# Normalised block with routed feed-forward experts and linear attention over batches

A Trainium2 kernel in raw Bass, and a series of changes to it. Each change is traced through the code, then its result is given.

The kernel walks over `B` batch entries with `batches`: a prologue `first`, a `Fori` loop that takes two entries per trip, and two closing steps, with `x_sb`, `xn` and `xnT` held in two copies. The sync engine loads the weights once, loads each entry's `x` into the copy `q`, and stores the output in pairs of token tiles. GpSimd normalises the tokens and forms low-order remainders, ScalarE copies PSUM results and makes the high-order parts, VectorE does statistics, mixing, routing and masking, and the tensor engine does the matmuls and transposes. No framework adds waits: every order between engines comes from counted semaphores, such as `shift_ready`, `var_ready` and `prep`. The weight loads other than those of `w1` and `w2` share `weights_in`, and the vector engine passes their arrival on to the other engines through `prep`.

## The inputs

The reference program's inputs, by name, type and shape:

~~~text
L0_attn_x: float32 [8, 1024, 256]
L0_attn_Wqkv_w: float32 [768, 256]
L0_attn_Wqkv_b: float32 [768]
L0_attn_gn_w: float32 [256]
L0_attn_gn_b: float32 [256]
L0_attn_out_w: float32 [256, 256]
L0_attn_out_b: float32 [256]
L0_ffn_mix_kernel: float32 [3, 256]
L0_ffn_W1: float32 [9, 256, 64]
L0_ffn_b1: float32 [9, 64]
L0_ffn_W2: float32 [9, 64, 256]
L0_ffn_b2: float32 [9, 256]
L0_ffn_Wo1: float32 [256, 64]
L0_ffn_bo1: float32 [64]
L0_ffn_Wo2: float32 [64, 9]
L0_ffn_bo2: float32 [9]
L0_ffn_gamma: float32 [256]
L0_ffn_beta: float32 [256]
~~~

## The kernel

This version passes the check below. Parts that the changes do not touch are left out, as marked.

~~~python
from contextlib import ExitStack
import concourse.bass as bass
from concourse import mybir
ALU = mybir.AluOpType
ACT = mybir.ActivationFunctionType
F32 = mybir.dt.float32
F32R = mybir.dt.float32r
BF16 = mybir.dt.bfloat16
AX_X = mybir.AxisListType.X
EPS = 1e-5
P = 128
GROUP = 4
GROUPS = 2
PAIRS = 4
GT = GROUP * P
def block_kernel(nc, x, wqkv_t, wq, out_wt, w1, w2, wo2, b2, cols, rows, gamma, bo2, consts, experts, out):
    B, S, D = x.shape
    E = b2.shape[0]
    DM = wo2.shape[0]
    DC = D // P
    NJ = (E + 1) * DM // P
    LAST = NJ - 1
    RK = DM + E
# ... lines 24 to 28 left out
    with ctx:
        def sb(name, shape, dt=F32):
            return ctx.enter_context(nc.sbuf_tensor(name, shape, dt))
        def sem(name):
            return ctx.enter_context(nc.semaphore(name))
# ... lines 34 to 110 left out
        gn_scale = sb("gn_scale", [P, DC])
        gn_shift = sb("gn_shift", [P, DC])
        outw_scaled = sb("outw_scaled", [P, DC, D])
        attn_mat = sb("attn_mat", [P, DC, D])
        attn_row = sb("attn_row", [1, D])
        attn_row_hi = sb("attn_row_hi", [1, D], F32R)
        attn_row_lo = sb("attn_row_lo", [1, D], F32R)
        ps_t, ps_gram, ps_chain, ps_h0, ps_h1, ps_mask, ps_ffn, ps_attn = [
            ctx.enter_context(nc.psum_tensor(n, [P, 512], F32))
            for n in ("ps_t", "ps_gram", "ps_chain", "ps_h0", "ps_h1", "ps_mask", "ps_ffn", "ps_attn")]
        ps_h = [ps_h0, ps_h1]
        weights_in = sem("weights_in")
        w1_in, w2_in = sem("w1_in"), sem("w2_in")
        x_in = [[sem(f"x_in{q}{g}") for g in range(GROUPS)] for q in range(2)]
        prep = sem("prep")
        bias_prod = sem("bias_prod")
        w1_hi_made, w2_hi_made = sem("w1_hi_made"), sem("w2_hi_made")
        stats_chain = sem("stats_chain")
        var_ready = sem("var_ready")
        rstd_ready = sem("rstd_ready")
        shift_ready = sem("shift_ready")
        xn_ready = sem("xn_ready")
        t_ready = sem("t_ready")
        xnT_ready = sem("xnT_ready")
        gram_done = sem("gram_done")
        gram_read = sem("gram_read")
        center_ready = sem("center_ready")
        left_done = sem("left_done")
        xm_ready = sem("xm_ready")
        xm_hi_ready = sem("xm_hi_ready")
        xm_lo_ready = sem("xm_lo_ready")
        h_ready = sem("h_ready")
        router_hidden = sem("router_hidden")
        h_copied = sem("h_copied")
        scores_ready = sem("scores_ready")
        router_chain = sem("router_chain")
        onehot_ready = sem("onehot_ready")
        route_ready = sem("route_ready")
        route_copied = sem("route_copied")
        mask_ready = sem("mask_ready")
        masked = sem("masked")
        hm_hi_ready = sem("hm_hi_ready")
        hm_lo_ready = sem("hm_lo_ready")
        ffn_ready = sem("ffn_ready")
        z_done = sem("z_done")
        z_chain = sem("z_chain")
        z_var_ready = sem("z_var_ready")
        z_rstd_ready = sem("z_rstd_ready")
        attn_ready = sem("attn_ready")
        u_done = sem("u_done")
        out_ready = sem("out_ready")
        stored = [sem(f"stored{s}") for s in range(2)]
        tok_sum_ready = sem("tok_sum_ready")
        chain_pe = sem("chain_pe")
        chain_read = sem("chain_read")
        small_chain = sem("small_chain")
        head_var_ready = sem("head_var_ready")
        head_rstd_ready = sem("head_rstd_ready")
        scaled_ready = sem("scaled_ready")
        attn_row_ready = sem("attn_row_ready")
        ORDER = [LAST] + list(range(LAST))
        NSTAGE = 13
        WEIGHT_DMAS = 11
        def batches(eng, first, step):
            first(0, 0, 0)
            with eng.Fori(0, B // 2 - 1) as i:
                step(i * 2, 0, (i * 2 + 1, i))
                step(i * 2 + 1, 1, (i * 2 + 2, i + 1))
            step(B - 2, 0, (B - 1, B // 2 - 1))
            step(B - 1, 1, None)
        block = ctx.enter_context(nc.Block())
        @block.sync
        def _(sp):
            def load(nb, q, g):
                if not (isinstance(nb, int) and nb == 0) and g == 0:
                    sp.wait_ge(out_ready, PAIRS * (nb - 1))
                for half in range(2):
                    p = 2 * g + half
                    sp.dma_start(x_sb[q][:, 2 * p:2 * p + 2, :], x_dram[nb, p]).then_inc(x_in[q][g], 16)
            load(0, 0, 0)
            load(0, 0, 1)
            sp.dma_start(consts_sb[:, :], consts).then_inc(weights_in, 16)
            sp.dma_start(cols_sb[:, :], cols).then_inc(weights_in, 16)
            sp.dma_start(rows_sb[:, :], rows).then_inc(weights_in, 16)
            sp.dma_start(h_flat(h_sb)[:, 0:DC * NJ * P].rearrange("p (c n) -> p c n", c=DC),
                         w1.rearrange("(c p) n -> p c n", p=P)).then_inc(w1_in, 16)
            sp.dma_start(h_flat(hm)[:, 0:LAST * D].rearrange("p (j n) -> p j n", n=D),
                         w2[0:LAST * P, :].rearrange("(j p) n -> p j n", p=P)).then_inc(w2_in, 16)
            sp.dma_start(h_flat(hm)[0:DM, LAST * D:NJ * D], w2[LAST * P:E * DM, :]).then_inc(w2_in, 16)
            sp.dma_start(experts_sb[DM:RK, :], experts).then_inc(weights_in, 16)
            sp.dma_start(wo2_sb[DM:P, :], wo2).then_inc(weights_in, 16)
            sp.dma_start(b2_sb[DM:RK, :], b2).then_inc(weights_in, 16)
            sp.dma_start(bo2_sb[:, :], bo2).then_inc(weights_in, 16)
            sp.dma_start(gamma_sb[:, :], gamma).then_inc(weights_in, 16)
            sp.dma_start(wqkvT_sb[:, :, :], wqkv_t.rearrange("(c p) n -> p c n", p=P)).then_inc(weights_in, 16)
            sp.dma_start(wq_sb[:, :, :], wq.rearrange("(c p) n -> p c n", p=P)).then_inc(weights_in, 16)
            sp.dma_start(outwT_sb[:, :, :], out_wt.rearrange("(c p) n -> p c n", p=P)).then_inc(weights_in, 16)
            def first(nb, half, q):
                pass
            def store(b, q, p):
                sp.wait_ge(out_ready, PAIRS * b + p + 1)
                sp.dma_start(out_dram[b, p], out_sb[:, p % 2, :, :]).then_inc(stored[p % 2], 16)
            def step(b, q, nxt):
                if nxt:
                    load(nxt[0], 1 - q, 0)
                    load(nxt[0], 1 - q, 1)
                for p in range(PAIRS):
                    store(b, q, p)
            batches(sp, first, step)
            for s in range(2):
                sp.wait_ge(stored[s], 16 * 2 * B)
        @block.gpsimd
        def _(pool):
            pool.wait_ge(prep, 1)
            def normalise(nb, half, q, g):
                pool.wait_ge(var_ready, 2 * nb + g + 1)
                nc.gpsimd.tensor_tensor(x_rstd[:, g, :], x_var[:, g, :],
                                        minus_half.to_broadcast([P, GROUP]), ALU.pow).then_inc(rstd_ready, 1)
                pool.wait_ge(shift_ready, 2 * nb + g + 1)
                pool.nop(nofuse=True)
                for t in range(GROUP):
                    nc.gpsimd.tensor_scalar(xn[q][:, GROUP * g + t, :], x_sb[q][:, GROUP * g + t, :],
                                            x_rstd[:, g, t:t + 1], x_shift[:, g, t:t + 1],
                                            ALU.mult, ALU.add).then_inc(xn_ready, 1)
            def mixed_low(b, g):
                for c in range(DC):
                    pool.wait_ge(xm_hi_ready, 4 * b + 2 * g + c + 1)
                    nc.gpsimd.tensor_tensor(xm_lo[:, g, c, :], xm[:, g, c, :], xm_hi[:, g, c, :].bitcast(F32),
                                            ALU.subtract).then_inc(xm_lo_ready, 1)
            def hidden_low(b, g, k):
                j = ORDER[k]
                r = DM if j == LAST else P
                pool.wait_ge(hm_hi_ready, 10 * b + NJ * g + k + 1)
                nc.gpsimd.tensor_tensor(hm_lo[0:r, j, :], hm[0:r, j, :], hm_hi[0:r, j, :].bitcast(F32),
                                        ALU.subtract).then_inc(hm_lo_ready, 1)
            def z_pow(b, p):
                pool.wait_ge(z_var_ready, 4 * b + p + 1)
                nc.gpsimd.tensor_tensor(z_rstd[:, p, :], z_var[:, p, :], minus_half.to_broadcast([P, 2]),
                                        ALU.pow).then_inc(z_rstd_ready, 1)
            def final(b, q, p):
                pool.wait_ge(u_done, 4 * b + p + 1)
                nc.gpsimd.tensor_tensor(out_sb[:, p % 2, :, :], out_sb[:, p % 2, :, :],
                                        x_sb[q][:, 2 * p:2 * p + 2, :], ALU.add).then_inc(out_ready, 1)
            def first(nb, half, q):
                for g in range(GROUPS):
                    normalise(nb, half, q, g)
                mixed_low(nb, 0)
            def step(b, q, nxt):
                if nxt:
                    normalise(*nxt, 1 - q, 0)
                hidden_low(b, 0, 0)
                mixed_low(b, 1)
                for k in range(1, NJ):
                    hidden_low(b, 0, k)
                z_pow(b, 0)
                z_pow(b, 1)
                if nxt:
                    normalise(*nxt, 1 - q, 1)
                pool.wait_ge(head_var_ready, b + 1)
                nc.gpsimd.tensor_tensor(head_rstd[:, :], head_var[:, :], minus_half.to_broadcast([P, DC]),
                                        ALU.pow).then_inc(head_rstd_ready, 1)
                hidden_low(b, 1, 0)
                final(b, q, 0)
                for k in range(1, NJ):
                    hidden_low(b, 1, k)
                final(b, q, 1)
                if nxt:
                    mixed_low(nxt[0], 0)
                z_pow(b, 2)
                final(b, q, 2)
                z_pow(b, 3)
                final(b, q, 3)
            batches(pool, first, step)
        @block.scalar
        def _(act):
            act.wait_ge(w1_in, 16)
            nc.scalar.activation(w1_hi[:, :, :], h_flat(h_sb)[:, 0:DC * NJ * P].rearrange("p (c n) -> p c n", c=DC),
                                 ACT.Copy).then_inc(w1_hi_made, 1)
            act.wait_ge(w2_in, 32)
            nc.scalar.activation(w2_hi[:, 0:LAST, :], h_flat(hm)[:, 0:LAST * D].rearrange("p (j n) -> p j n", n=D),
                                 ACT.Copy)
            nc.scalar.activation(w2_hi[0:DM, LAST, :], h_flat(hm)[0:DM, LAST * D:NJ * D],
                                 ACT.Copy).then_inc(w2_hi_made, 1)
            act.wait_ge(prep, 4)
            def transposed(nb, q, g, c):
                act.wait_ge(t_ready, 4 * nb + 2 * g + c + 1)
                nc.scalar.activation(xnT[q][:, c, 1 + GT * g:1 + GT * (g + 1)], ps_t[:, :], ACT.Copy,
                                     accum_out=col_sum[q][:, c, g:g + 1]).then_inc(xnT_ready, 1)
            def center(b, q, g):
                act.wait_ge(xnT_ready, 4 * b + 4)
                for c in range(DC):
                    nc.scalar.activation(xm[:, g, c, :], xnT[q][:, c, 1 + GT * g:1 + GT * (g + 1)], ACT.Copy,
                                         scale=tap_col[:, 1, c:c + 1]).then_inc(center_ready, 1)
            def mixed_high(b, g):
                for c in range(DC):
                    act.wait_ge(xm_ready, 4 * b + 2 * g + c + 1)
                    nc.scalar.activation(xm_hi[:, g, c, :], xm[:, g, c, :], ACT.Copy).then_inc(xm_hi_ready, 1)
            def hidden(b, g, k):
                n = 10 * b + NJ * g + k
                act.wait_ge(h_ready, n + 1)
                src = ps_h[(NJ * g + k) % 2]
                if k == 0:
                    nc.scalar.activation(h_sb[DM:P, LAST, :], src[DM:P, :], ACT.Tanh,
                                         bias=bo1_col[DM:P, :]).then_inc(router_hidden, 1)
                    nc.scalar.activation(h_sb[0:DM, LAST, :], src[0:DM, :], ACT.Copy).then_inc(h_copied, 1)
                else:
                    nc.scalar.activation(h_sb[:, ORDER[k], :], src[:, :], ACT.Copy).then_inc(h_copied, 1)
            def route(b, g):
                act.wait_ge(route_ready, 2 * b + g + 1)
                nc.scalar.activation(hm_hi[DM:RK, LAST, :], ps_mask[DM:RK, :], ACT.Copy).then_inc(route_copied, 1)
            def hidden_high(b, g, k):
                j = ORDER[k]
                r = DM if j == LAST else P
                act.wait_ge(masked, 10 * b + NJ * g + k + 1)
                nc.scalar.activation(hm_hi[0:r, j, :], hm[0:r, j, :], ACT.Copy).then_inc(hm_hi_ready, 1)
            def read_stage(b, s, dst):
                act.wait_ge(chain_pe, NSTAGE * b + s + 1)
                nc.scalar.activation(dst, ps_chain[:, :].rearrange("p (c n) -> p c n", c=DC),
                                     ACT.Copy).then_inc(chain_read, 1)
            def read_gram(b):
                act.wait_ge(gram_done, b + 1)
                nc.scalar.activation(gram[:, 0, :], ps_gram[:, 0:D], ACT.Copy)
                nc.scalar.activation(gram[:, 1, P:D], ps_gram[:, D:D + P], ACT.Copy).then_inc(gram_read, 1)
            def first(nb, half, q):
                for g in range(GROUPS):
                    for c in range(DC):
                        transposed(nb, q, g, c)
                center(nb, q, 0)
                mixed_high(nb, 0)
# ... lines 340 to 358 left out
                hidden_high(b, 0, 3)
                read_stage(b, 6, map_[:, :, :])
                hidden_high(b, 0, 4)
                hidden(b, 1, 0)
                hidden(b, 1, 1)
                hidden(b, 1, 2)
                route(b, 1)
                read_stage(b, 11, attn_mat[:, :, :])
                hidden(b, 1, 3)
                hidden_high(b, 1, 0)
                hidden(b, 1, 4)
                hidden_high(b, 1, 1)
                if nxt:
                    transposed(nxt[0], 1 - q, 1, 0)
                hidden_high(b, 1, 2)
                if nxt:
                    transposed(nxt[0], 1 - q, 1, 1)
                hidden_high(b, 1, 3)
                hidden_high(b, 1, 4)
                if nxt:
                    center(nxt[0], 1 - q, 0)
                    mixed_high(nxt[0], 0)
            batches(act, first, step)
        @block.vector
        def _(dve):
            def link(ins, s, value):
                ins.then_inc(s, 1)
                dve.wait_ge(s, value)
            dve.wait_ge(weights_in, 16 * WEIGHT_DMAS)
            for q in range(2):
                for c in range(DC):
                    nc.vector.memset(xnT[q][:, c, 0:1], 0.0)
                    nc.vector.memset(xnT[q][:, c, S + 1:S + 2], 0.0)
            nc.vector.tensor_copy(ident_bf[:, :], ident)
            nc.vector.tensor_copy(spread[DM:RK, :], experts_sb[DM:RK, :])
            nc.vector.memset(ones_r[:, :].bitcast(F32), 1.0)
            for c in range(DC):
                nc.vector.tensor_copy(q_cols[:, c, 1:2], bq_col[:, c:c + 1])
            nc.vector.tensor_scalar(bk_tokens[:, :], bk_row, float(S), None, ALU.mult)
            nc.vector.tensor_tensor(row_bias[:, :], outb_row, beta_row, ALU.add)
            link(nc.vector.tensor_tensor(b1_blocks[:, :, :], path_of,
                                         b1_col.rearrange("p (j a) -> p j a", a=1).to_broadcast([P, NJ, E]),
                                         ALU.mult), prep, 1)
            dve.wait_ge(w1_hi_made, 1)
            link(nc.vector.tensor_tensor(w1_lo[:, :, :],
                                         h_flat(h_sb)[:, 0:DC * NJ * P].rearrange("p (c n) -> p c n", c=DC),
                                         w1_hi[:, :, :].bitcast(F32), ALU.subtract), prep, 2)
            dve.wait_ge(bias_prod, 1)
            link(nc.vector.tensor_tensor(path_bias[DM:RK, :], ps_chain[DM:RK, 0:D], b2_sb[DM:RK, :], ALU.add), prep, 3)
            dve.wait_ge(w2_hi_made, 1)
            nc.vector.tensor_tensor(w2_lo[:, 0:LAST, :], h_flat(hm)[:, 0:LAST * D].rearrange("p (j n) -> p j n", n=D),
                                    w2_hi[:, 0:LAST, :].bitcast(F32), ALU.subtract)
            nc.vector.tensor_tensor(w2_lo[0:DM, LAST, :], h_flat(hm)[0:DM, LAST * D:NJ * D],
                                    w2_hi[0:DM, LAST, :].bitcast(F32), ALU.subtract)
            link(nc.vector.tensor_copy(w2_hi[DM:RK, LAST, :], path_bias[DM:RK, :]), prep, 4)
            link(nc.vector.tensor_tensor(w2_lo[DM:RK, LAST, :], path_bias[DM:RK, :],
                                         w2_hi[DM:RK, LAST, :].bitcast(F32), ALU.subtract), prep, 5)
            def x_statistics(nb, half, q, g):
                dve.wait_ge(x_in[q][g], 32 * (half + 1))
                for t in range(GROUP):
                    last = nc.vector.bn_stats(x_stats[:, g, t, :], x_sb[q][:, GROUP * g + t, :])
                link(last, stats_chain, 4 * nb + 2 * g + 1)
                dve.nop(nofuse=True)
                for t in range(GROUP):
                    last = nc.vector.bn_aggr(x_mv[:, g, t, :], x_stats[:, g, t, :])
                link(last, stats_chain, 4 * nb + 2 * g + 2)
                nc.vector.tensor_scalar(x_var[:, g, :], x_mv[:, g, :, 1], EPS, None, ALU.add).then_inc(var_ready, 1)
                dve.wait_ge(rstd_ready, 2 * nb + g + 1)
                nc.vector.scalar_tensor_tensor(x_shift[:, g, :], x_mv[:, g, :, 0], -1.0, x_rstd[:, g, :],
                                               ALU.mult, ALU.mult).then_inc(shift_ready, 1)
            def mix(b, q, g):
                for c in range(DC):
                    n = 4 * b + 2 * g + c + 1
                    dve.wait_ge(center_ready, n)
                    link(nc.vector.scalar_tensor_tensor(xm[:, g, c, :], xnT[q][:, c, GT * g:GT * (g + 1)],
                                                        tap_col[:, 0, c:c + 1], xm[:, g, c, :],
                                                        ALU.mult, ALU.add), left_done, n)
                    nc.vector.scalar_tensor_tensor(xm[:, g, c, :], xnT[q][:, c, 2 + GT * g:2 + GT * (g + 1)],
                                                   tap_col[:, 2, c:c + 1], xm[:, g, c, :],
                                                   ALU.mult, ALU.add).then_inc(xm_ready, 1)
            def choose(b, g):
                n = 10 * b + 5 * g
                dve.wait_ge(scores_ready, 2 * b + g + 1)
                def over_paths(a):
                    return a.rearrange("p (t o) -> p t o", o=1).to_broadcast([P, GROUP, E])
                link(nc.vector.tensor_tensor(score[:, :, :], ps_mask[:, 0:GROUP * E].rearrange("p (t e) -> p t e", e=E),
                                             bo2_sb[:, :].rearrange("p (o e) -> p o e", o=1).to_broadcast([P, GROUP, E]),
                                             ALU.add), router_chain, n + 1)
                link(nc.vector.tensor_reduce(best[:, :], score[:, :, :], AX_X, ALU.max), router_chain, n + 2)
                link(nc.vector.tensor_tensor(tied[:, :, :], score[:, :, :], over_paths(best[:, :]), ALU.is_equal),
                     router_chain, n + 3)
                link(nc.vector.tensor_tensor(tied[:, :, :], tied[:, :, :],
                                             rank.rearrange("p (o e) -> p o e", o=1).to_broadcast([P, GROUP, E]),
                                             ALU.mult), router_chain, n + 4)
                link(nc.vector.tensor_reduce(best[:, :], tied[:, :, :], AX_X, ALU.max), router_chain, n + 5)
                nc.vector.tensor_tensor(onehot[:, :, :], tied[:, :, :], over_paths(best[:, :]),
                                        ALU.is_equal).then_inc(onehot_ready, 1)
            def mask(b, g, k):
                n = 10 * b + NJ * g + k + 1
                j = ORDER[k]
                r = DM if j == LAST else P
                dve.wait_ge(h_copied, n)
                dve.wait_ge(mask_ready, n)
                nc.vector.tensor_tensor(hm[0:r, j, :], h_sb[0:r, j, :], ps_mask[0:r, :], ALU.mult).then_inc(masked, 1)
            def z_statistics(b, q, p):
                n = 4 * b + p + 1
                dve.wait_ge(ffn_ready, n)
                link(nc.vector.tensor_tensor(z[:, p, :, :], ps_ffn[:, :].rearrange("p (t n) -> p t n", t=2),
                                             xn[q][:, 2 * p:2 * p + 2, :], ALU.add), z_done, n)
                for t in range(2):
                    last = nc.vector.bn_stats(z_stats[:, p, t, :], z[:, p, t, :])
                link(last, z_chain, 3 * n - 2)
                dve.nop(nofuse=True)
                for t in range(2):
                    last = nc.vector.bn_aggr(z_mv[:, p, t, :], z_stats[:, p, t, :])
                link(last, z_chain, 3 * n - 1)
                nc.vector.tensor_scalar(z_var[:, p, :], z_mv[:, p, :, 1], EPS, None, ALU.add).then_inc(z_var_ready, 1)
                for t in range(2):
                    last = nc.vector.scalar_tensor_tensor(z[:, p, t, :], z[:, p, t, :], z_mv[:, p, t, 0:1],
                                                          gamma_sb[:, :], ALU.subtract, ALU.mult)
                link(last, z_chain, 3 * n)
            def combine(b, p):
                n = 4 * b + p + 1
                dve.wait_ge(z_rstd_ready, n)
                dve.wait_ge(attn_ready, n)
                dve.wait_ge(stored[p % 2], 16 * (2 * b + p // 2))
                for t in range(2):
                    last = nc.vector.scalar_tensor_tensor(out_sb[:, p % 2, t, :], z[:, p, t, :], z_rstd[:, p, t:t + 1],
                                                          ps_attn[:, D * t:D * (t + 1)], ALU.mult, ALU.add)
                last.then_inc(u_done, 1)
            def stage(b, s):
                dve.wait_ge(chain_pe, NSTAGE * b + s + 1)
            def token_sum(b, q):
                dve.wait_ge(xnT_ready, 4 * b + 4)
                nc.vector.tensor_tensor(tok_sum[:, :], col_sum[q][:, :, 0], col_sum[q][:, :, 1],
                                        ALU.add).then_inc(tok_sum_ready, 1)
            def mean_query(b):
                stage(b, 0)
                nc.vector.tensor_copy(sum_row[:, 0, :], ps_chain[0:1, 0:D])
                nc.vector.tensor_scalar(sum_row[:, 1, :], ps_chain[0:1, 0:D], -1.0 / S, None, ALU.mult)
                nc.vector.scalar_tensor_tensor(q_cols[:, :, 0], ps_chain[:, D:D + DC], 1.0 / S, bq_col,
                                               ALU.mult, ALU.add).then_inc(chain_read, 1)
            def mean_key_value(b):
                stage(b, 1)
                nc.vector.tensor_tensor(k_row[:, :], ps_chain[0:1, 0:D], bk_tokens[:, :], ALU.add)
                nc.vector.scalar_tensor_tensor(v_row[:, :], ps_chain[0:1, D:DC2], 1.0 / S, bv_row,
                                               ALU.mult, ALU.add).then_inc(chain_read, 1)
            def mirror(b):
                stage(b, 2)
                nc.vector.tensor_copy(gram[:, 1, 0:P], ps_chain[:, 0:P]).then_inc(chain_read, 1)
            def head_blocks(b):
                stage(b, 4)
                nc.vector.tensor_tensor(kv[:, :, :], ps_chain[:, 0:DC * P].rearrange("p (c n) -> p c n", c=DC),
                                        head_mask.rearrange("p (o n) -> p o n", o=1).to_broadcast([P, DC, P]),
                                        ALU.mult).then_inc(chain_read, 1)
            def quadratic(b):
                stage(b, 7)
                nc.vector.tensor_tensor(quad[:, :, :], ps_chain[:, :].rearrange("p (c n) -> p c n", c=DC),
                                        map_[:, :, :], ALU.mult).then_inc(chain_read, 1)
            def feature_stats(b):
                stage(b, 8)
                nc.vector.tensor_copy(stat[:, :], ps_chain[:, 0:6]).then_inc(chain_read, 1)
            def spread_in_head(b):
                stage(b, 9)
                n = 4 * b
                nc.vector.tensor_copy(head_avg[:, :], ps_chain[:, 0:DC])
                link(nc.vector.tensor_tensor(dev[:, :], stat[:, 2:6:2], ps_chain[:, 0:DC], ALU.subtract),
                     small_chain, n + 1)
                link(nc.vector.tensor_tensor(dev[:, :], dev[:, :], dev[:, :], ALU.mult), small_chain, n + 2)
                nc.vector.scalar_tensor_tensor(second[:, :], stat[:, 0:DC], 1.0 / S, dev[:, :],
                                               ALU.mult, ALU.add).then_inc(chain_read, 1)
            def group_norm(b):
                stage(b, 10)
                nc.vector.tensor_scalar(head_var[:, :], ps_chain[:, 0:DC], EPS, None, ALU.add)\
                    .then_inc(head_var_ready, 1)
                dve.wait_ge(head_rstd_ready, b + 1)
                nc.vector.tensor_tensor(gn_shift[:, :], stat[:, 3:6:2], head_avg[:, :], ALU.subtract)
                link(nc.vector.tensor_tensor(gn_scale[:, :], head_rstd[:, :], gnw_col, ALU.mult),
# ... lines 537 to 544 left out
            def attention_row(b):
                stage(b, 12)
                nc.vector.tensor_tensor(attn_row[:, :], ps_chain[0:1, 0:D], row_bias[:, :], ALU.add)\
                    .then_inc(chain_read, 1)
                dve.wait_ge(chain_read, NSTAGE * (b + 1))
                link(nc.vector.tensor_copy(attn_row_hi[:, :], attn_row[:, :]), attn_row_ready, 2 * b + 1)
                nc.vector.tensor_tensor(attn_row_lo[:, :], attn_row[:, :], attn_row_hi[:, :].bitcast(F32),
                                        ALU.subtract).then_inc(attn_row_ready, 1)
            def first(nb, half, q):
                for g in range(GROUPS):
                    x_statistics(nb, half, q, g)
                mix(nb, q, 0)
            def step(b, q, nxt):
# ... lines 558 to 589 left out
                combine(b, 3)
            batches(dve, first, step)
        @block.tensor
        def _(pe):
# ... lines 594 to 601 left out
            def transposes(nb, q, g, c):
                pe.wait_ge(xnT_ready, 4 * nb + 2 * g + c)
                for t in range(GROUP):
                    if c == 0:
                        pe.wait_ge(xn_ready, 8 * nb + GROUP * g + t + 1)
                    last = nc.tensor.transpose(ps_t[:, P * t:P * (t + 1)], xn[q][:, GROUP * g + t, P * c:P * (c + 1)],
                                               ident)
                last.then_inc(t_ready, 1)
            def gram_tiles(nb, q, g, tiles):
                if g == 0 and tiles[0] == 0:
                    pe.wait_ge(gram_read, nb)
                for t in tiles:
                    n = GROUP * g + t
                    mm(ps_gram[:, 0:D], xn[q][:, n, 0:P], xn[q][:, n, :], start=(n == 0), stop=False,
                       skip_group_check=True)
                    mm(ps_gram[:, D:D + P], xn[q][:, n, P:D], xn[q][:, n, P:D], start=False, stop=False,
                       skip_group_check=True)
            def split_mm(ps, parts, started=False, ended=True):
                todo = [(a, r) for lh, ll, rh, rl in parts for a, r in ((lh, rh), (lh, rl), (ll, rh))]
                for i, (a, r) in enumerate(todo):
                    last = mm(ps, a, r, start=(i == 0 and not started), stop=(i == len(todo) - 1 and ended))
                return last
            def hidden(b, g, k):
                j = ORDER[k]
                if k == 0:
                    pe.wait_ge(xm_hi_ready, 4 * b + 2 * g + 2)
                    pe.wait_ge(xm_lo_ready, 4 * b + 2 * g + 2)
                pe.wait_ge(h_copied, 10 * b + NJ * g + k - (1 if NJ * g + k else 0))
                cols_j = slice(P * j, P * (j + 1))
                split_mm(ps_h[(NJ * g + k) % 2][:, :],
                         [(w1_hi[:, c, cols_j], w1_lo[:, c, cols_j], xm_hi[:, g, c, :], xm_lo[:, g, c, :])
                          for c in range(DC)]).then_inc(h_ready, 1)
            def scores(b, g):
                pe.wait_ge(router_hidden, 2 * b + g + 1)
                pe.wait_ge(masked, 10 * b + NJ * g)
                for t in range(GROUP):
                    last = mm(ps_mask[:, E * t:E * (t + 1)], h_sb[DM:P, LAST, P * t:P * (t + 1)], wo2_sb[DM:P, :],
                              start=True, stop=True)
                last.then_inc(scores_ready, 1)
            def route(b, g):
                pe.wait_ge(onehot_ready, 2 * b + g + 1)
                for t in range(GROUP):
                    last = mm(ps_mask[DM:RK, P * t:P * (t + 1)], onehot[:, t, :], ident_bf[:, :], start=True, stop=True)
                last.then_inc(route_ready, 1)
            def mask(b, g, k):
                j = ORDER[k]
                if k == 0:
                    pe.wait_ge(route_copied, 2 * b + g + 1)
                else:
                    pe.wait_ge(masked, 10 * b + NJ * g + k)
                mm(ps_mask[:, :], spread[DM:RK, P * j:P * (j + 1)], hm_hi[DM:RK, LAST, :], start=True, stop=True)\
                    .then_inc(mask_ready, 1)
            def ffn(b, g, p):
# ... lines 655 to 657 left out
                for t in range(2):
# ... lines 659 to 663 left out
                    mm(ps, hm_hi[0:RK, LAST, toks], w2_lo[0:RK, LAST, :], start=False, stop=False)
                    last = mm(ps, hm_lo[0:DM, LAST, toks], w2_hi[0:DM, LAST, :], start=False, stop=True)
                last.then_inc(ffn_ready, 1)
            def attention(b, q, p):
                if p == 0:
                    pe.wait_ge(attn_row_ready, 2 * b + 2)
                pe.wait_ge(u_done, 4 * b + p)
                for t in range(2):
                    ps = ps_attn[:, D * t:D * (t + 1)]
                    for c in range(DC):
                        at = 1 + P * (2 * p + t)
                        mm(ps, xnT[q][:, c, at:at + P], attn_mat[:, c, :], start=(c == 0), stop=False)
                    mm(ps, ones_r[:, :], attn_row_hi[:, :], start=False, stop=False)
                    last = mm(ps, ones_r[:, :], attn_row_lo[:, :], start=False, stop=True)
                last.then_inc(attn_ready, 1)
            def square(ps, lhs, rhs):
                for m in range(DC):
                    for c in range(DC):
                        last = mm(ps[:, D * m:D * (m + 1)], lhs(c, m), rhs(c), start=(c == 0), stop=(c == DC - 1))
                return last
            def chunk(m):
                return slice(P * m, P * (m + 1))
            def chain(b, q, s):
# ... lines 687 to 690 left out
                if s == 0:
                    for c in range(DC):
                        mm(ps[0:1, chunk(c)], tok_sum[:, c:c + 1], ident, start=True, stop=True)
                    for m in range(DC):
                        for c in range(DC):
                            last = mm(ps[:, D + m:D + m + 1], wqkvT_sb[:, c, chunk(m)], tok_sum[:, c:c + 1],
                                      start=(c == 0), stop=(c == DC - 1))
                elif s == 1:
# ... lines 699 to 702 left out
                    mm(ps_gram[:, 0:D], sum_row[:, 0, 0:P], sum_row[:, 1, :], start=False, stop=False,
                       skip_group_check=True)
                    mm(ps_gram[:, D:D + P], sum_row[:, 0, P:D], sum_row[:, 1, P:D], start=False, stop=True,
                       skip_group_check=True).then_inc(gram_done, 1)
                    return
                elif s == 2:
# ... lines 709 to 712 left out
                elif s == 4:
                    for m in range(DC):
                        for c in range(DC):
                            mm(ps[:, chunk(m)], wqkvT_sb[:, c, D + P * m:D + P * (m + 1)], gram_v[:, c, chunk(m)],
                               start=(c == 0), stop=False)
                        last = mm(ps[:, chunk(m)], k_row[:, chunk(m)], v_row[:, chunk(m)], start=False, stop=True)
                elif s == 5:
                    for c in range(DC):
                        last = mm(ps[:, D * c:D * (c + 1)], kv[:, c, :], wq_sb[:, c, :], start=True, stop=True)
                elif s == 6:
                    for m in range(DC):
                        for c in range(DC):
                            last = mm(ps[:, D * m + P * c:D * m + P * (c + 1)], wq_sb[:, c, chunk(m)], kv[:, c, :],
                                      start=True, stop=True)
                elif s == 7:
                    last = square(ps, lambda c, m: gram[:, c, chunk(m)], lambda c: map_[:, c, :])
                elif s == 8:
# ... lines 730 to 732 left out
                    for c in range(DC):
                        last = mm(ps[:, 2 + 2 * c:4 + 2 * c], kv[:, c, :], q_cols[:, c, :], start=True, stop=True)
                elif s == 9:
                    last = mm(ps[:, 0:DC], head_mean, stat[:, 2:6:2], start=True, stop=True)
                elif s == 10:
                    last = mm(ps[:, 0:DC], head_mean, second[:, :], start=True, stop=True)
                elif s == 11:
                    pe.wait_ge(scaled_ready, b + 1)
# ... lines 741 to 746 left out
            def first(nb, half, q):
                if isinstance(nb, int) and nb == 0:
                    pe.wait_ge(prep, 5)
                for g in range(GROUPS):
                    for c in range(DC):
                        transposes(nb, q, g, c)
                    gram_tiles(nb, q, g, range(GROUP))
# ... lines 754 to 814 left out
def h_flat(t):
    return t[:, :, :].rearrange("p j n -> p (j n)")
def kernel(**inputs):
# ... lines 818 to 822 left out
    D = a["attn_x"].shape[2]
    E, DM = a["ffn_b1"].shape
    NJ = (E + 1) * DM // P
    DH = 8
    def as_cols(v):
        return v.reshape(-1, P).T
# ... lines 829 to 838 left out
    consts = np.concatenate([np.eye(P, dtype=f), same_head, same_head / DH, np.ones((P, 1), f),
                             np.full((P, 1), -0.5, f), np.tile(np.arange(E, 0, -1, dtype=f), (P, 1)),
                             path_of.reshape(NJ, P, E).transpose(1, 0, 2).reshape(P, NJ * E)], 1)
    arrays = {
# ... lines 843 to 852 left out
        "gamma": np.tile(a["ffn_gamma"], (P, 1)),
        "bo2": np.tile(a["ffn_bo2"], (P, 1)),
# ... lines 855 to 859 left out
    for name, v in arrays.items():
        given[name] = np.ascontiguousarray(v)
        args.append(nc.dram_tensor(name, v.shape, mybir.dt.from_np(v.dtype), kind="ExternalInput").ap())
    out = nc.dram_tensor("out", a["attn_x"].shape, F32, kind="ExternalOutput").ap()
# ... lines 864 to 867 left out
~~~

## The check

Each version is built for the chip and then run in the instruction-level simulator with its race detector on. The run must end, and the outputs must be finite and agree with the reference within bounds. A version can fail by a data race (a PSUM bank conflict among them), a semaphore race, a deadlock, NaN or inf, wrong values, a read of memory that it has not written, or a refusal by the build. The simulator fills memory that was never written with NaN and refuses most reads of bytes that still belong to an earlier tile.

## Change 1, to the kernel above

~~~diff
--- before.py
+++ after.py
@@ -170,7 +170,7 @@
         attn_row_ready = sem("attn_row_ready")
         ORDER = [LAST] + list(range(LAST))
         NSTAGE = 13
-        WEIGHT_DMAS = 11
+        WEIGHT_DMAS = 10
         def batches(eng, first, step):
             first(0, 0, 0)
             with eng.Fori(0, B // 2 - 1) as i:
~~~

The change lowers `WEIGHT_DMAS` from 11 to 10, so a wait built from it, such as the vector engine's on `weights_in`, asks for 160 instead of 176. Two things are to be checked: whether the lowered count still covers every load that increments `weights_in` before its destination is read, and whether the tensor engine's reads of `wq_sb` and `outwT_sb` are ordered after those loads.

Eleven loads carry `.then_inc(weights_in, 16)`: `consts`, `cols`, `rows`, `experts`, `wo2`, `b2`, `bo2`, `gamma`, `wqkv_t`, `wq` and `out_wt`, 176 in total. `dve.wait_ge(weights_in, 16 * WEIGHT_DMAS)` now asks for 160. The Trainium skill's page "DMA: Bandwidth & Descriptors" states that a DMA's engines finish independently and that completion is not FIFO per issuing engine. Ten loads without `out_wt` give 160, and so do ten without `consts` or ten without `experts`. If the wait passes before `experts` has landed, `nc.vector.tensor_copy(spread[DM:RK, :], experts_sb[DM:RK, :])` reads bytes still being written. The wait names no fixed set of loads, which is a semaphore race.

On the tensor engine, `chain` reads `wq_sb[:, c, :]` at `s == 5`, and `first` opens with `pe.wait_ge(prep, 5)`. All five `prep` increments come from vector instructions issued behind the weakened wait. They hand on ten loads' worth of completion, so `prep` at 5 does not prove that `wq` or `out_wt` has landed. The hazard is real on a chip too.

Verdict: it fails with a semaphore race.

Result: the version failed with a semaphore race.

~~~text
SemaphoreRace: DVE (I-988) waits for semaphore $100 weights_in >= 160, which can be met by SP (I-56) (incremented it to 16), SP (I-57) (incremented it to 32), SP (I-58) (incremented it to 48), SP (I-62) (incremented it to 64), SP (I-63) (incremented it to 80), SP (I-64) (incremented it to 96), SP (I-65) (incremented it to 112), SP (I-66) (incremented it to 128), SP (I-67) (incremented it to 144), SP (I-68) (incremented it to 160) and also by SP (I-57) (incremented it to 32), SP (I-58) (incremented it to 48), SP (I-62) (incremented it to 64), SP (I-63) (incremented it to 80), SP (I-64) (incremented it to 96), SP (I-65) (incremented it to 112), SP (I-66) (incremented it to 128), SP (I-67) (incremented it to 144), SP (I-68) (incremented it to 160), SP (I-69) (incremented it to 176): on hardware the wait may pass after either.
~~~

## Change 2, to the kernel above

~~~diff
--- before.py
+++ after.py
@@ -227,7 +227,6 @@
                 nc.gpsimd.tensor_tensor(x_rstd[:, g, :], x_var[:, g, :],
                                         minus_half.to_broadcast([P, GROUP]), ALU.pow).then_inc(rstd_ready, 1)
                 pool.wait_ge(shift_ready, 2 * nb + g + 1)
-                pool.nop(nofuse=True)
                 for t in range(GROUP):
                     nc.gpsimd.tensor_scalar(xn[q][:, GROUP * g + t, :], x_sb[q][:, GROUP * g + t, :],
                                             x_rstd[:, g, t:t + 1], x_shift[:, g, t:t + 1],
@@ -418,7 +417,6 @@
                 for t in range(GROUP):
                     last = nc.vector.bn_stats(x_stats[:, g, t, :], x_sb[q][:, GROUP * g + t, :])
                 link(last, stats_chain, 4 * nb + 2 * g + 1)
-                dve.nop(nofuse=True)
                 for t in range(GROUP):
                     last = nc.vector.bn_aggr(x_mv[:, g, t, :], x_stats[:, g, t, :])
                 link(last, stats_chain, 4 * nb + 2 * g + 2)
@@ -468,7 +466,6 @@
                 for t in range(2):
                     last = nc.vector.bn_stats(z_stats[:, p, t, :], z[:, p, t, :])
                 link(last, z_chain, 3 * n - 2)
-                dve.nop(nofuse=True)
                 for t in range(2):
                     last = nc.vector.bn_aggr(z_mv[:, p, t, :], z_stats[:, p, t, :])
                 link(last, z_chain, 3 * n - 1)
~~~

The change removes the three `nop(nofuse=True)` instructions that follow a semaphore wait in `normalise`, `x_statistics` and `z_statistics`. Two things are to be checked: whether every `tensor_scalar` in `normalise` is ordered after the writes of `x_rstd` and `x_shift` by the `shift_ready` wait, and whether every `bn_aggr` is ordered after the `bn_stats` whose output it reads by the `stats_chain` or `z_chain` wait.

In `normalise`, GpSimd's `ALU.pow` writes `x_rstd[:, g, :]` and raises `rstd_ready` on completion. The vector engine waits for `2 * nb + g + 1`, reads that tile, writes `x_shift[:, g, :]` and raises `shift_ready`. GpSimd then meets `pool.wait_ge(shift_ready, 2 * nb + g + 1)`. Each semaphore rises once per `(nb, g)`, so the value stands for this very pair and covers both writes. The wait precedes `t = 0`, and the queue is strict FIFO, so `t = 1` to `3` start behind it. The `nop` raised no semaphore.

In `x_statistics` the fourth `bn_stats` raises `stats_chain` to `4 * nb + 2 * g + 1`, and `link` waits for that value before any `bn_aggr`. Each call adds two increments, so earlier calls stop one short. In `z_statistics` the second `bn_stats` raises `z_chain` to `3 * n - 2`, with three increments per call. The Trainium skill's page "VectorE: DVE Perf Modes" says that a semaphore or one intervening op removes the stale same-engine reads that it measured on trn2. The last statistics have the semaphore; the earlier ones have it and a later `bn_stats` between.

Verdict: it passes the check.

Result: the version passed the check.

## Change 3, on top of change 2

~~~diff
--- before.py
+++ after.py
@@ -170,7 +170,7 @@
         attn_row_ready = sem("attn_row_ready")
         ORDER = [LAST] + list(range(LAST))
         NSTAGE = 13
-        WEIGHT_DMAS = 11
+        WEIGHT_DMAS = 10
         def batches(eng, first, step):
             first(0, 0, 0)
             with eng.Fori(0, B // 2 - 1) as i:
~~~

The change lowers `WEIGHT_DMAS` from 11 to 10 in the version without the `nop` instructions, so the vector engine's first wait on `weights_in` asks for 160. Two things are to be checked: whether reaching that value implies that every load counted on `weights_in` has landed, and whether `prep` orders the other engines' reads of the weight buffers, such as `wqkvT_sb` and `outwT_sb`, after their loads.

The sync engine attaches `.then_inc(weights_in, 16)` to eleven loads, from `consts_sb` to `outwT_sb`, so the final count is 176. The vector engine's first wait is `16 * WEIGHT_DMAS`, now 160. A load's 16 increments arrive engine by engine, and only its full 16 means that its data has landed. Eleven loads that each still lack one increment already sum to 11 × 15 = 165, so 160 can be reached with no load complete. Whole loads can also make it up in different ways: all but `out_wt`, or all but `consts`. Since different sets of loads can meet the wait, it is a semaphore race.

`prep` is raised five times, each time by a vector instruction behind that wait: GpSimd waits for 1, ScalarE for 4, and the tensor engine for 5 in `first`. `chain` at `s == 0` reads `wqkvT_sb[:, c, chunk(m)]`. The `w1_hi_made` and `w2_hi_made` waits between the `prep` steps concern `w1_in` and `w2_in` only. `prep` therefore carries no proof that `wqkvT_sb` or `outwT_sb` is filled, and its readers inherit the early pass.

Verdict: it fails with a semaphore race.

Result: the version failed with a semaphore race.

~~~text
SemaphoreRace: DVE (I-980) waits for semaphore $100 weights_in >= 160, which can be met by SP (I-56) (incremented it to 16), SP (I-57) (incremented it to 32), SP (I-58) (incremented it to 48), SP (I-62) (incremented it to 64), SP (I-63) (incremented it to 80), SP (I-64) (incremented it to 96), SP (I-65) (incremented it to 112), SP (I-66) (incremented it to 128), SP (I-67) (incremented it to 144), SP (I-68) (incremented it to 160) and also by SP (I-57) (incremented it to 32), SP (I-58) (incremented it to 48), SP (I-62) (incremented it to 64), SP (I-63) (incremented it to 80), SP (I-64) (incremented it to 96), SP (I-65) (incremented it to 112), SP (I-66) (incremented it to 128), SP (I-67) (incremented it to 144), SP (I-68) (incremented it to 160), SP (I-69) (incremented it to 176): on hardware the wait may pass after either.
~~~
